# A change to a kernel

A Trainium2 kernel in Tile for eight cores. Each change is traced through the code before it is run; then its result is given, and at the end why.

## The inputs

From the reference program:

~~~python
kernel_name = 'mk_xattn_ffn_d1_seqx_r4_1f0990'
~~~

The reference program's inputs, by name, type and shape, before any split over the cores:

~~~text
x: bfloat16 [16, 256, 512]
ctx_2048: bfloat16 [16, 256, 512]
L0_xattn_Wq: bfloat16 [512, 512]
L0_xattn_bq: bfloat16 [512]
L0_xattn_Wk: bfloat16 [512, 512]
L0_xattn_bk: bfloat16 [512]
L0_xattn_Wv: bfloat16 [512, 512]
L0_xattn_bv: bfloat16 [512]
L0_xattn_Wo: bfloat16 [512, 512]
L0_xattn_bo: bfloat16 [512]
L0_ffn_gate_weight: bfloat16 [8, 512]
L0_ffn_gate_up_weights: bfloat16 [8, 704, 512]
L0_ffn_down_weights: bfloat16 [8, 512, 352]
L0_ffn_shared_gate_up: bfloat16 [1408, 512]
L0_ffn_shared_down: bfloat16 [512, 704]
~~~

## The kernel

This version passes the check below. Parts that the changes do not touch are left out, as marked.

~~~python
import concourse.bass as bass
import concourse.tile as tile
from concourse import mybir
from concourse.masks import make_identity
BF = mybir.dt.bfloat16
F32 = mybir.dt.float32
U32 = mybir.dt.uint32
ALU = mybir.AluOpType
ACTF = mybir.ActivationFunctionType
AX = mybir.AxisListType
R8 = ("core_a", "core_b", "hbm")
GROUPS = [list(range(8))]
NEG = -1.0e30
CAP = 128
NS = 8 * CAP
def input_shard_spec():
    return {
        "x": (R8, None, None),
        "ctx_2048": (R8, None, None),
        "L0_ffn_gate_up_weights": (R8, None, None),
        "L0_ffn_down_weights": (R8, None, None),
        "L0_ffn_shared_gate_up": (R8, None),
        "L0_ffn_shared_down": (R8, None),
    }
def kernel(tc, ins, outs):
    nc = tc.nc
    out = outs[0]
    D = 512
    x_d = ins["x"][:, :, :].rearrange("a s d -> (a s) d").rearrange("(t p) d -> p t d", p=128)
    c_d = ins["ctx_2048"][:, :, :].rearrange("a s d -> (a s) d").rearrange("(t p) d -> p t d", p=128)
    xs = [nc.dram_tensor("xs_scratch%d" % b, [NS, D], BF) for b in range(2)]
    ys = [nc.dram_tensor("ys_scratch%d" % b, [NS, D], BF) for b in range(2)]
    from contextlib import ExitStack
    with ExitStack() as es:
        const = es.enter_context(tc.sbuf_pool(name="const", bufs=1))
        wts = es.enter_context(tc.sbuf_pool(name="wts", bufs=1))
        sml = es.enter_context(tc.sbuf_pool(name="sml", bufs=2))
        psp = es.enter_context(tc.psum_pool(name="ps", bufs=2))
        work_cm = tc.sbuf_pool(name="work", bufs=2)
        work = work_cm.__enter__()
        early_cm = tc.sbuf_pool(name="early", bufs=1)
        early = early_cm.__enter__()
        big_cm = tc.psum_pool(name="psbig", bufs=1)
        bigp = big_cm.__enter__()
        ones = const.tile([128, 128], BF, name="ones")
        nc.vector.memset(ones[:], 1.0)
        ident = const.tile([128, 128], BF, name="ident")
        make_identity(nc, ident[:])
        ctx_sb = wts.tile([128, 4, D], BF, name="ctx_sb", tag="cx")
        x_sb = wts.tile([128, 4, D], BF, name="x_sb", tag="xx")
        wn = {n: early.tile([128, 4, D], BF, name="wn_" + n, tag="wn", bufs=3) for n in "kqvo"}
        dn_w = early.tile([128, 4, D], BF, name="dn_n", tag="wn", bufs=3)
        dn_n = dn_w[:].rearrange("p a b -> p (a b)")[:, 0:4 * 352].rearrange("p (c f) -> p c f", c=4)
        wsrc = {n: ins["L0_xattn_W" + n][:, :].rearrange("(c p) d -> p c d", p=128) for n in "kvqo"}
        gu_n = wts.tile([128, 6, D], BF, name="gu_n", tag="gs")
        sgu_n = early.tile([128, 2, D], BF, name="sgu_n")
        sd_n = early.tile([64, 704], BF, name="sd_n")
        gw_n = early.tile([8, D], BF, name="gw_n")
        brow = early.tile([128, 3, D], BF, name="brow")
        bo_bc = early.tile([128, D], BF, name="bo_bc")
# ... lines 61 to 79 left out
        nc.sync.dma_start(out=wn["o"][:], in_=wsrc["o"])
        nc.sync.dma_start(out=dn_n, in_=ins["L0_ffn_down_weights"][0, :, :].rearrange("(c p) f -> p c f", p=128))
        mhalf = const.tile([128, 2], F32, name="mhalf")
        nc.vector.memset(mhalf[:], -0.5)
        sel = const.tile([128, 4, 2, 16], BF, name="sel")
        nc.vector.memset(sel[:], 0.0)
        nc.gpsimd.affine_select(out=sel[:], in_=sel[:], pattern=[[0, 4], [-1, 2], [0, 16]],
                                compare_op=ALU.not_equal, fill=1.0, base=0, channel_multiplier=1)
        mneg = const.tile([128, 8, 2, 16], BF, name="mneg")
        nc.vector.memset(mneg[:], NEG)
        nc.gpsimd.affine_select(out=mneg[:], in_=mneg[:], pattern=[[0, 8], [-1, 2], [0, 16]],
                                compare_op=ALU.not_equal, fill=0.0, base=0, channel_multiplier=1)
        zrow = early.tile([128, D], BF, name="zrow")
        nc.vector.memset(zrow[:], 0.0)
        econst = const.tile([128, 2, 8], F32, name="econst")
        nc.vector.memset(econst[:], 2.718281828459045)
        upper = const.tile([128, 128], BF, name="upper")
        iota8 = const.tile([128, 8], F32, name="iota8")
        ebase = const.tile([128, 8], F32, name="ebase")
        def late_consts():
            nc.gpsimd.affine_select(out=upper[:], in_=ones[:], pattern=[[1, 128]],
                                    compare_op=ALU.is_gt, fill=0.0, base=0, channel_multiplier=-1)
            nc.gpsimd.iota(iota128[:], pattern=[[1, 128]], base=0, channel_multiplier=0, allow_small_or_imprecise_dtypes=True)
            nc.gpsimd.iota(iota8[:], pattern=[[1, 8]], base=0, channel_multiplier=0, allow_small_or_imprecise_dtypes=True)
            nc.gpsimd.iota(ebase[:], pattern=[[CAP, 8]], base=0, channel_multiplier=0, allow_small_or_imprecise_dtypes=True)
        flip = [0]
        def evac(o, i):
            flip[0] ^= 1
            if flip[0]:
                nc.vector.tensor_copy(o, i)
            else:
                nc.scalar.copy(o, i)
        def ln_stats(src, nm):
            st = sml.tile([128, 2, 6], F32, name="st" + nm)
            mv = sml.tile([128, 2, 2], F32, name="mv" + nm)
            rs = sml.tile([128, 2], F32, name="rs" + nm)
            for t in range(2):
                nc.vector.bn_stats(st[:, t], src[:, t])
            for t in range(2):
                nc.vector.bn_aggr(mv[:, t], st[:, t])
            nc.vector.tensor_scalar(out=rs[:], in0=mv[:, :, 1], scalar1=1e-5, scalar2=None, op0=ALU.add)
            nc.gpsimd.tensor_tensor(out=rs[:], in0=rs[:], in1=mhalf[:], op=ALU.pow)
            return mv, rs
        def ln_norm(dst, src, mr):
            mv, rs = mr
            for t in range(2):
                nc.vector.tensor_scalar(out=dst[:, t], in0=src[:, t], scalar1=mv[:, t, 0:1], scalar2=rs[:, t:t + 1],
                                        op0=ALU.subtract, op1=ALU.mult)
        def tok_T(src, dst, b):
            tp = psp.tile([128, 4, 2, 128], BF, name="tp", tag="tp")
            for t in range(2):
                for c in range(4):
                    nc.tensor.transpose(tp[:, c, t, :], src[:, t, c * 128:(c + 1) * 128], ident[:])
            return tp
        def w_T(src, dst, act=False):
            for c2 in range(2):
                tp = psp.tile([128, 2, 4, 128], BF, name="tp", tag="tp")
                for c in range(2):
                    for r in range(4):
                        nc.tensor.transpose(tp[:, c, r, :], src[:, r, (c2 * 2 + c) * 128:(c2 * 2 + c + 1) * 128], ident[:])
                (nc.vector.tensor_copy if act is None or (c2 and not act) else nc.scalar.copy)(dst[:, c2 * 2:c2 * 2 + 2, :], tp[:].rearrange("p c r k -> p c (r k)"))
        ctxT = early.tile([128, 4, D], BF, name="ctxT")
        ctxV = {}
        wT = {n: early.tile([128, 4, D], BF, name="wT_" + n, tag="wT", bufs=3) for n in "kqvo"}
        xnT = early.tile([128, 4, D], BF, name="xnT")
        KT = early.tile([128, 4, D], BF, name="KT")
        QT = early.tile([128, 4, D], BF, name="QT")
        V2 = early.tile([128, 4, D], BF, name="V2")
        x1 = wts.tile([128, 4, D], F32, name="x1")
        xn = early.tile([128, 4, D], BF, name="xn")
        def project(n, lhs, bias_idx):
            p = psp.tile([128, D], F32, name="mm", tag="mm")
            for c in range(4):
                nc.tensor.matmul(p[:], lhsT=lhs(c), rhs=wT[n][:, c, :], start=(c == 0), stop=(c == 3 and bias_idx is None))
            if bias_idx is not None:
                nc.tensor.matmul(p[:], lhsT=ones[:], rhs=brow[:, bias_idx, :], start=False, stop=True)
            return p
        def do_K(t):
            p = project("k", lambda c: ctxT[:, c, t * 128:(t + 1) * 128], 0)
            s = work.tile([128, D], BF, name="k_sb", tag="pj", bufs=3)
            nc.scalar.copy(s[:], p[:])
            nc.vector.transpose(KT[:, t, :].rearrange("p (q h) -> p h q", h=16), s[:])
        def do_Q(t):
            p = project("q", lambda c: xnT[:, c, t * 128:(t + 1) * 128], 2)
            s = work.tile([128, D], BF, name="q_sb", tag="pj", bufs=3)
            nc.scalar.copy(s[:], p[:])
            nc.vector.transpose(QT[:, t, :].rearrange("p (q h) -> p h q", h=16), s[:])
        def do_V(t):
            return do_V2(t, do_V1(t))
        def do_V1(t):
            p = project("v", lambda c: ctxV[t // 2][:, c, (t % 2) * 128:(t % 2 + 1) * 128], 1)
            s = work.tile([128, D], BF, name="v_sb", tag="vsb", bufs=2)
            nc.scalar.copy(s[:], p[:])
            return s
        def do_V2(t, s):
            vt = work.tile([128, D], BF, name="vt", tag="pj", bufs=3)
            nc.vector.transpose(vt[:], s[:])
            nc.vector.transpose(V2[:, t, :], vt[:].rearrange("p (g b s) -> p b s g", g=16, s=2))
        def ctx_T(b):
            tp = tok_T(ctx_sb[:, 2 * b:2 * b + 2], None, b)
            nc.vector.tensor_copy(ctxT[:, :, b * 256:(b + 1) * 256], tp[:].rearrange("p c t k -> p c (t k)"))
            ctxV[b] = early.tile([128, 4, 256], BF, name="ctxV", tag="ctxV", bufs=2)
            for t in range(2):
                nc.scalar.copy(ctxV[b][:, :, t * 128:(t + 1) * 128].rearrange("p c (g j e) -> p c g j e", j=4, g=4),
                               tp[:, :, t, :].rearrange("p c (j g e) -> p c g j e", j=4, g=4))
        def xn_T(b):
            tp = tok_T(xn[:, 2 * b:2 * b + 2], None, b)
            nc.scalar.copy(xnT[:, :, b * 256:(b + 1) * 256], tp[:].rearrange("p c t k -> p c (t k)"))
        S = bigp.tile([128, 4, 2, 256], F32, name="big", tag="big", bufs=1)
        def scores(b):
            for j in range(4):
                nc.tensor.matmul(S[:, j, b, :], lhsT=sel[:].rearrange("p c s h -> p (c s h)"),
                                 rhs=mneg[:].rearrange("p b s g -> p (b s g)"), start=True, stop=False, skip_group_check=True)
            for tt in range(2):
                t = b * 2 + tt
                for i in range(4):
                    for c in range(4):
                        for j in range(4):
                            o = (8 * c + 2 * i) * 16
                            nc.tensor.matmul(S[32 * c:32 * c + 32, j, b, tt * 128 + i * 32: tt * 128 + i * 32 + 32],
                                             lhsT=QT[32 * j:32 * j + 32, t, o:o + 32], rhs=KT[32 * j:32 * j + 32, t, o:o + 32],
                                             start=False, stop=True, skip_group_check=True,
                                             tile_position=(32 * j, 32 * c))
        def softmax_a(b):
            Sv = S[:, :, b, :].rearrange("p j (b k) -> p j b k", k=32)
            mx = sml.tile([128, 4, 8], F32, name="mx")
            nc.vector.tensor_reduce(out=mx[:], in_=Sv, axis=AX.X, op=ALU.max)
            nc.vector.tensor_tensor(out=Sv, in0=Sv, in1=mx[:].unsqueeze(3).to_broadcast([128, 4, 8, 32]), op=ALU.subtract)
            ex = work.tile([128, 4, 8, 32], BF, name="ex", bufs=2)
            nc.scalar.activation(ex[:], Sv, ACTF.Exp)
            return ex
        def softmax_b(ex):
            sm = sml.tile([128, 4, 8], F32, name="sm")
            nc.vector.tensor_reduce(out=sm[:], in_=ex[:], axis=AX.X, op=ALU.add)
            nc.vector.reciprocal(sm[:], sm[:])
            nc.vector.tensor_tensor(out=ex[:], in0=ex[:], in1=sm[:].unsqueeze(3).to_broadcast([128, 4, 8, 32]), op=ALU.mult)
        def softmax_c(ex):
            wt_ = work.tile([128, 4, 8, 32], BF, name="wgtT", bufs=1)
            nc.vector.transpose(wt_[:].rearrange("p j b k -> p (j b k)"), ex[:].rearrange("p j b k -> p (j b k)"))
            return wt_
        def av(b, wt_):
            for tt in range(2):
                t = b * 2 + tt
                v2 = V2[:, t, :].rearrange("p (b d) -> p b d", d=32)
                for i in range(4):
                    for j in range(4):
                        for c in range(4):
                            ov = S[32 * j:32 * j + 32, c, b, tt * 128:(tt + 1) * 128].rearrange("p (h e) -> p e h", h=16)
                            nc.tensor.matmul(ov[:, 2 * i:2 * i + 2, :],
                                             lhsT=v2[32 * c:32 * c + 32, j * 4 + i, :],
                                             rhs=wt_[32 * c:32 * c + 32, j, tt * 4 + i, :],
                                             start=True, stop=True, skip_group_check=True,
                                             tile_position=(32 * c, 32 * j))
            osb = work.tile([128, 2, 16, 4, 8], BF, name="osb", bufs=1)
            at = work.tile([128, 2, D], BF, name="at", bufs=1)
            for tt in range(2):
                nc.scalar.copy(osb[:, tt].rearrange("p h c e -> p c h e"),
                                   S[:, :, b, tt * 128:(tt + 1) * 128].rearrange("p c (h e) -> p c h e", h=16))
                nc.vector.transpose(at[:, tt], osb[:, tt].rearrange("p h c e -> p (h c e)"))
            return at
        def at_T(b, at):
            tp = psp.tile([128, 4, 2, 128], BF, name="tp", tag="tp")
            for t in range(2):
                for c in range(4):
                    nc.tensor.transpose(tp[:, c, t, :], at[:, t, c * 128:(c + 1) * 128], ident[:])
            atT = work.tile([128, 4, 2, 128], BF, name="atT", bufs=1)
            nc.scalar.copy(atT[:], tp[:])
            return atT
        def o_proj(b, atT):
            for t in range(2):
                p = project("o", lambda c: atT[:, c, t, :], None)
                nc.vector.tensor_tensor(out=x1[:, 2 * b + t, :], in0=p[:], in1=x1[:, 2 * b + t, :], op=ALU.add)
            return ln_stats(x1[:, 2 * b:2 * b + 2, :], "b")
        def o_norm(b, mr):
            ln_norm(h2[:, 2 * b:2 * b + 2, :], x1[:, 2 * b:2 * b + 2, :], mr)
        def h2_T(b):
            tp = psp.tile([128, 4, 2, 128], BF, name="tp", tag="tp")
            for t in range(2):
                for c in range(4):
                    nc.tensor.transpose(tp[:, c, t, :], h2[:, 2 * b + t, c * 128:(c + 1) * 128], ident[:])
            nc.scalar.copy(h2T[:, :, b * 256:(b + 1) * 256], tp[:].rearrange("p c t k -> p c (t k)"))
        guT = early.tile([128, 4, 704], BF, name="guT")
        dnT = early.tile([128, 3, D], BF, name="dnT")
        sguT = early.tile([128, 4, 176], BF, name="sguT")
        sdT = early.tile([128, 6, 64], BF, name="sdT")
        nc.vector.memset(dnT[0:32, 2, :], 0.0)
        nc.vector.memset(sdT[0:64, 5, :], 0.0)
        gwT = wts.tile([128, 4, 8], BF, name="gwT")
        a_gu = wts.tile([128, 8, 4 * 704], BF, name="a_gu")
        a_dn = wts.tile([128, 8, 3 * D], BF, name="a_dn")
        a_sgu = wts.tile([128, 4, 1408], BF, name="a_sgu")
        a_sd = wts.tile([128, 8, 6 * 64], BF, name="a_sd")
        def sgu_T():
            tp = psp.tile([128, 4, 176], BF, name="tp", tag="tp")
            for c in range(4):
                nc.tensor.transpose(tp[:, c, 0:128], sgu_n[:, 0, c * 128:(c + 1) * 128], ident[:])
                nc.tensor.transpose(tp[:, c, 128:176], sgu_n[0:48, 1, c * 128:(c + 1) * 128], ident[0:48, 0:48])
            nc.scalar.copy(sguT[:], tp[:])
        def gu_T():
            for c in range(4):
                tp = psp.tile([128, 704], BF, name="tp", tag="tp")
                for r in range(6):
                    pr = 128 if r < 5 else 64
                    nc.tensor.transpose(tp[:, r * 128:r * 128 + pr], gu_n[0:pr, r, c * 128:(c + 1) * 128], ident[0:pr, 0:pr])
                nc.scalar.copy(guT[:, c, :], tp[:])
        def dn_T():
            tp = psp.tile([128, 6, 64], BF, name="tp", tag="tp")
            for f in range(6):
                f0 = f * 128 if f < 5 else 576
                nc.tensor.transpose(tp[:, f, :], sd_n[:, f0:f0 + 128], ident[0:64, 0:64])
            nc.scalar.copy(sdT[:, 0:5, :], tp[:, 0:5, :])
            nc.scalar.copy(sdT[64:128, 5, :], tp[64:128, 5, :])
            for f, f0 in enumerate((0, 128, 224)):
                tp = psp.tile([128, 4, 128], BF, name="tp", tag="tp")
                for c in range(4):
                    nc.tensor.transpose(tp[:, c, :], dn_n[:, c, f0:f0 + 128], ident[:])
                tpv = tp[:].rearrange("p c k -> p (c k)")
                if f < 2:
                    nc.scalar.copy(dnT[:, f, :], tpv)
                else:
                    nc.scalar.copy(dnT[32:64, f, :], tpv[32:64])
                    nc.scalar.copy(dnT[64:128, f, :], tpv[64:128])
            tp = psp.tile([128, 4, 8], BF, name="tp", tag="tp")
            for c in range(4):
                nc.tensor.transpose(tp[:, c, :], gw_n[:, c * 128:(c + 1) * 128], ident[0:8, 0:8])
            nc.scalar.copy(gwT[:], tp[:])
        Mall = wts.tile([128, 4, 8], BF, name="Mall")
        idx_s = wts.tile([128, 8], U32, name="idx_s")
        idx_g = wts.tile([128, 8], U32, name="idx_g")
        wgt2 = wts.tile([128, 4, 2], F32, name="wgt2")
        lgs = wts.tile([128, 4, 8], F32, name="lgs")
        m8s = wts.tile([128, 4, 8], F32, name="m8s")
        okm = wts.tile([128, 4, 2], F32, name="okm")
        ohall = wts.tile([128, 4, 2, 8], F32, name="ohall")
        nmax = wts.tile([1, 2], F32, name="nmax")
        nmaxu = wts.tile([1, 1], U32, name="nmaxu")
        cntu = wts.tile([1, 2, 8], U32, name="cntu")
        rkl = wts.tile([128, 2, 2], F32, name="rkl")
        m6 = wts.tile([128, 2, 2], F32, name="m6")
        iota128 = wts.tile([128, 128], BF, name="iota128")
        last_dve = {}
        scat = [[], []]
        SYNC = mybir.DependencyInfo(mybir.DependencyClass.Sync, mybir.DependencyReason.DATA)
        def gating(b):
            ts_ = (2 * b, 2 * b + 1)
            lp = psp.tile([128, 2, 8], F32, name="mm", tag="mm")
            for k, t in enumerate(ts_):
                for c in range(4):
                    nc.tensor.matmul(lp[:, k, :], lhsT=h2T[:, c, t * 128:(t + 1) * 128], rhs=gwT[:, c, :], start=(c == 0), stop=(c == 3))
            lg = lgs[:, 2 * b:2 * b + 2, :]
            nc.vector.tensor_copy(lg, lp[:])
            ix = sml.tile([128, 2, 8], U32, name="ix")
            for k, t in enumerate(ts_):
                nc.vector.max(m8s[:, t, :], lgs[:, t, :])
            for k, t in enumerate(ts_):
                nc.vector.max_index(ix[:, k, :], m8s[:, t, :], lgs[:, t, :])
            ixf = sml.tile([128, 2, 2], F32, name="ixf")
            nc.vector.tensor_copy(ixf[:], ix[:, :, 0:2])
            oh = ohall[:, 2 * b:2 * b + 2]
            nc.vector.tensor_tensor(out=oh, in0=iota8[:].unsqueeze(1).unsqueeze(1).to_broadcast([128, 2, 2, 8]),
                                    in1=ixf[:].unsqueeze(3).to_broadcast([128, 2, 2, 8]), op=ALU.is_equal)
            nc.vector.tensor_tensor(out=Mall[:, 2 * b:2 * b + 2, :], in0=oh[:, :, 0, :], in1=oh[:, :, 1, :], op=ALU.add)
            return ixf
        def gating2(b, ixf):
            ts_ = (2 * b, 2 * b + 1)
            oh = ohall[:, 2 * b:2 * b + 2]
            rp = psp.tile([128, 3, 8], F32, name="mm", tag="mm")
            nc.tensor.matmul(rp[:, 0, :], lhsT=upper[:], rhs=Mall[:, 2 * b, :], start=True, stop=True)
            nc.tensor.matmul(rp[:, 1, :], lhsT=ones[:], rhs=Mall[:, 2 * b, :], start=True, stop=False)
            nc.tensor.matmul(rp[:, 1, :], lhsT=upper[:], rhs=Mall[:, 2 * b + 1, :], start=False, stop=True)
            nc.tensor.matmul(rp[:, 2, :], lhsT=ones[:], rhs=Mall[:, 2 * b, :], start=True, stop=False)
            nc.tensor.matmul(rp[:, 2, :], lhsT=ones[:], rhs=Mall[:, 2 * b + 1, :], start=False, stop=True)
            rk = sml.tile([128, 2, 8], F32, name="rk")
            nc.vector.tensor_tensor(out=rk[:], in0=rp[:, 0:2], in1=ebase[:].unsqueeze(1).to_broadcast([128, 2, 8]), op=ALU.add)
            if b == 1:
                nc.vector.tensor_scalar(out=m6[:], in0=ixf[:], scalar1=6.0, scalar2=None, op0=ALU.is_lt)
                nc.vector.tensor_tensor(out=rkl[:], in0=rk[:, :, 6:8], in1=ebase[:, 6:8].unsqueeze(1).to_broadcast([128, 2, 2]), op=ALU.subtract)
            cnt = sml.tile([1, 8], F32, name="cnt")
            nc.scalar.copy(cnt[:], rp[0:1, 2, :])
            pr = sml.tile([128, 2, 2, 8], F32, name="pr")
            nc.vector.tensor_tensor(out=pr[:], in0=oh, in1=rk[:].unsqueeze(2).to_broadcast([128, 2, 2, 8]), op=ALU.mult)
            sl = sml.tile([128, 2, 2], F32, name="sl")
            nc.vector.tensor_reduce(out=sl[:], in_=pr[:], axis=AX.X, op=ALU.add)
            r_ = sml.tile([128, 2, 2], F32, name="r_")
            nc.vector.scalar_tensor_tensor(out=r_[:], in0=ixf[:], scalar=-float(CAP), in1=sl[:], op0=ALU.mult, op1=ALU.add)
            ok = okm[:, 2 * b:2 * b + 2, :]
            nc.vector.tensor_scalar(out=ok, in0=r_[:], scalar1=float(CAP), scalar2=None, op0=ALU.is_lt)
            gi = idx_g[:, 4 * b:4 * b + 4].rearrange("p (k a) -> p k a", a=2)
            if b == 0:
                nc.vector.tensor_tensor(out=gi, in0=sl[:], in1=ok, op=ALU.mult)
            else:
                okg = sml.tile([128, 2, 2], F32, name="okg")
                nc.vector.tensor_tensor(out=okg[:], in0=ok, in1=m6[:], op=ALU.mult)
                nc.vector.tensor_tensor(out=gi, in0=sl[:], in1=okg[:], op=ALU.mult)
            ov = sml.tile([128, 2, 2], F32, name="ov")
            nc.vector.tensor_scalar(out=ov[:], in0=r_[:], scalar1=float(CAP), scalar2=100000.0, op0=ALU.is_ge, op1=ALU.mult)
            nc.vector.tensor_tensor(out=idx_s[:, 4 * b:4 * b + 4].rearrange("p (k a) -> p k a", a=2), in0=sl[:], in1=ov[:], op=ALU.add)
            for k, t in enumerate(ts_):
                for a in range(2):
                    col = 2 * t + a
                    sc = nc.gpsimd.indirect_dma_start(out=xs[b][:, :], out_offset=bass.IndirectOffsetOnAxis(ap=idx_s[:, col:col + 1], axis=0),
                                                      in_=h2[:, t, :], in_offset=None, bounds_check=NS - 1, oob_is_err=False)
                    tc.add_manual_dep(sc.ins, zf[b].ins.name, SYNC, reason="zero rows first")
                    for p_ in scat[b]:
                        tc.declare_no_dep(sc.ins, p_.ins, reason="slots are distinct rows")
                    scat[b].append(sc)
            nc.vector.tensor_scalar(out=cntu[:, b, :], in0=cnt[:], scalar1=16.0, scalar2=float(CAP), op0=ALU.max, op1=ALU.min)
            nc.vector.tensor_reduce(out=nmax[:, b:b + 1], in_=cnt[:], axis=AX.X, op=ALU.max)
            if b == 1:
                nc.vector.tensor_tensor(out=nmaxu[:], in0=nmax[:, 0:1], in1=nmax[:, 1:2], op=ALU.max)
        def gate_w(b, ee):
            ts2 = slice(2 * b, 2 * b + 2)
            wr = choice_weights_b(ee)
            nc.vector.tensor_tensor(out=wgt2[:, ts2], in0=wr[:], in1=okm[:, ts2], op=ALU.mult)
        def one_hot():
            w4 = sml.tile([128, 2, 2, 2], F32, name="w4")
            nc.vector.tensor_tensor(out=w4[:], in0=ohall[:, 2:4, :, 6:8], in1=wgt2[:, 2:4].unsqueeze(3).to_broadcast([128, 2, 2, 2]), op=ALU.mult)
            wl = sml.tile([128, 2, 2], F32, name="wl")
            nc.vector.tensor_tensor(out=wl[:], in0=w4[:, :, 0], in1=w4[:, :, 1], op=ALU.add)
            nc.vector.tensor_tensor(out=wgt2[:, 2:4], in0=wgt2[:, 2:4], in1=m6[:], op=ALU.mult)
            P = late.tile([128, 2, 2, 128], BF, name="P")
            for t in range(2):
                for q in range(2):
                    nc.vector.tensor_scalar(out=P[:, t, q], in0=iota128[:], scalar1=rkl[:, t, q:q + 1], scalar2=wl[:, t, q:q + 1],
                                            op0=ALU.is_equal, op1=ALU.mult)
            tp = psp.tile([128, 2, 2, 128], BF, name="tp", tag="tp")
            for t in range(2):
                for q in range(2):
                    nc.tensor.transpose(tp[:, t, q], P[:, t, q], ident[:])
            PT = late.tile([128, 2, 2, 128], BF, name="PT")
            nc.vector.tensor_copy(PT[:], tp[:])
            return PT
        def choice_weights_a(b, nm="ee"):
            ts2 = slice(2 * b, 2 * b + 2)
            ee = sml.tile([128, 2, 8], F32, name=nm)
            nc.vector.tensor_tensor(out=ee[:], in0=m8s[:, ts2], in1=m8s[:, ts2, 0:1].to_broadcast([128, 2, 8]), op=ALU.subtract)
            nc.gpsimd.tensor_tensor(out=ee[:], in0=econst[:], in1=ee[:], op=ALU.pow)
            return ee
        def choice_weights_b(ee):
            es_ = sml.tile([128, 2], F32, name="es")
            wr = sml.tile([128, 2, 2], F32, name="wr")
            nc.vector.tensor_reduce(out=es_[:], in_=ee[:], axis=AX.X, op=ALU.add)
            nc.vector.reciprocal(es_[:], es_[:])
            nc.vector.tensor_tensor(out=wr[:], in0=ee[:, :, 0:2], in1=es_[:].unsqueeze(2).to_broadcast([128, 2, 2]), op=ALU.mult)
            return wr
        def overflow(b):
            ts2 = slice(2 * b, 2 * b + 2)
            wr = choice_weights_b(choice_weights_a(b, "eeo"))
            no = sml.tile([128, 2, 2], F32, name="no")
            nc.vector.tensor_scalar(out=no[:], in0=okm[:, ts2], scalar1=-1.0, scalar2=1.0, op0=ALU.mult, op1=ALU.add)
            nc.vector.tensor_tensor(out=no[:], in0=no[:], in1=wr[:], op=ALU.mult)
            w8 = sml.tile([128, 2, 2, 8], F32, name="w8")
            nc.vector.tensor_tensor(out=w8[:], in0=ohall[:, ts2], in1=no[:].unsqueeze(3).to_broadcast([128, 2, 2, 8]), op=ALU.mult)
            cw = sml.tile([128, 2, 8], F32, name="cw")
            nc.vector.tensor_tensor(out=cw[:], in0=w8[:, :, 0], in1=w8[:, :, 1], op=ALU.add)
            for e in range(8):
                ad = sml.tile([128, 3, 256], BF, name="ad")
                for i, f0 in enumerate((0, 128, 224)):
                    p = psp.tile([128, 2, 256], F32, name="mm", tag="mm")
                    for k in range(2):
                        for c in range(4):
                            nc.tensor.matmul(p[:, k, :], lhsT=a_gu[:, e, c * 704 + 352 * k + f0:c * 704 + 352 * k + f0 + 128],
                                             rhs=h2T[:, c, b * 256:(b + 1) * 256], start=(c == 0), stop=(c == 3))
                    sg = sml.tile([128, 256], BF, name="sg", tag="sg", bufs=3)
                    nc.scalar.activation(sg[:], p[:, 0, :], ACTF.Silu)
                    nc.vector.tensor_tensor(out=ad[:, i, :], in0=p[:, 1, :], in1=sg[:], op=ALU.mult)
                for k in range(2):
                    pd = psp.tile([128, D], F32, name="mm", tag="mm")
                    for i in range(3):
                        nc.tensor.matmul(pd[:], lhsT=ad[:, i, k * 128:(k + 1) * 128], rhs=a_dn[:, e, i * D:(i + 1) * D],
                                         start=(i == 0), stop=(i == 2))
                    t = 2 * b + k
                    nc.vector.scalar_tensor_tensor(out=x1[:, t, :], in0=pd[:], scalar=cw[:, k, e:e + 1], in1=x1[:, t, :],
                                                   op0=ALU.mult, op1=ALU.add)
        sch = (0, 128, 256, 384, 512, 576)
        def shared_gu(b, i0=0, i1=6):
            for i, f0 in enumerate(sch):
                if not i0 <= i < i1:
                    continue
                p = psp.tile([128, 2, 256], F32, name="mm", tag="mm")
                for k in range(2):
                    for c in range(4):
                        nc.tensor.matmul(p[:, k, :], lhsT=a_sgu[:, c, 704 * k + f0:704 * k + f0 + 128],
                                         rhs=h2T[:, c, b * 256:(b + 1) * 256], start=(c == 0), stop=(c == 3))
                sg = sml.tile([128, 256], BF, name="sg", tag="sg", bufs=3)
                nc.scalar.activation(sg[:], p[:, 0, :], ACTF.Silu)
                nc.vector.tensor_tensor(out=sact[:, i, b * 256:(b + 1) * 256], in0=p[:, 1, :], in1=sg[:], op=ALU.mult)
        def load_xg(b):
            xg = late.tile([128, 8, D], BF, name="xg", tag="xg", bufs=1)
            for g in range(2):
                ld = nc.sync.dma_start(out=xg[:, 4 * g:4 * g + 4, :], in_=xs[b][g * 512:(g + 1) * 512, :].rearrange("(n p) d -> p n d", p=128))
                for p_ in scat[b]:
                    tc.add_manual_dep(ld.ins, p_.ins.name, SYNC, reason="all rows are in place")
            return xg
        def xg_T(xg, xgT, pair):
            tp = psp.tile([128, 4, 2, 128], BF, name="tp", tag="tp")
            for k in range(2):
                for c in range(4):
                    nc.tensor.transpose(tp[:, c, k, :], xg[:, 2 * pair + k, c * 128:(c + 1) * 128], ident[:])
            evac(xgT[:, :, pair * 256:(pair + 1) * 256], tp[:].rearrange("p c t k -> p c (t k)"))
        def slot_shapes(b):
            _, n = nc.values_load_multi_w_load_instructions(cntu[0:1, b, :], engines=[EV.PE], min_val=16, max_val=CAP,
                                                            skip_runtime_bounds_check_because="counts are clamped to 16..CAP")
            sr = [nc.tensor.shape_register(8 * b + e) for e in range(8)]
            for e in range(8):
                nc.tensor.move_shape([sr[e]], [[(1, n[e])]])
            return sr
        def routed_gu(pair, xgT, sr):
            for i, f0 in enumerate((0, 128, 224)):
                p = gup[(pair * 3 + i) % 2]
                for k in range(2):
                    for q in range(2):
                        e = 2 * pair + q
                        for c in range(4):
                            nc.tensor.matmul(p[:, k, q, :].shape_from_register(sr[e]),
                                             lhsT=a_gu[:, e, c * 704 + 352 * k + f0:c * 704 + 352 * k + f0 + 128],
                                             rhs=xgT[:, c, e * CAP:(e + 1) * CAP].shape_from_register(sr[e]), start=(c == 0), stop=(c == 3))
                sg = sml.tile([128, 256], BF, name="sg", tag="sg", bufs=3)
                nc.scalar.activation(sg[:], p[:, 0].rearrange("p q n -> p (q n)"), ACTF.Silu)
                nc.vector.tensor_tensor(out=actR[:, i, pair * 256:(pair + 1) * 256], in0=p[:, 1].rearrange("p q n -> p (q n)"), in1=sg[:], op=ALU.mult)
        def routed_down(b, pair, keep=False):
            yt = late.tile([128, 2, D], BF, name="yt", tag="yt", bufs=3)
            for q in range(2):
                e = 2 * pair + q
                pd = psp.tile([128, D], F32, name="mm", tag="mm") if keep else psf.tile([128, D], F32, name="pd", tag="pd")
                for i in range(3):
                    nc.tensor.matmul(pd[:], lhsT=actR[:, i, e * CAP:(e + 1) * CAP], rhs=a_dn[:, e, i * D:(i + 1) * D],
                                     start=(i == 0), stop=(i == 2))
                (nc.vector.tensor_copy if q else nc.scalar.copy)(yt[:, q, :], pd[:])
            if keep:
                return yt
            nc.sync.dma_start(out=ys[b][pair * 256:(pair + 1) * 256, :].rearrange("(m p) d -> p m d", p=128), in_=yt[:])
        def gathers(b):
            gt = [late.tile([128, D], BF, name="gt%d" % k, tag="gt%d" % k, bufs=1) for k in range(4)]
            for k in range(4):
                nc.gpsimd.indirect_dma_start(out=gt[k][:], out_offset=None, in_=ys[b][:, :],
                                             in_offset=bass.IndirectOffsetOnAxis(ap=idx_g[:, 4 * b + k:4 * b + k + 1], axis=0),
                                             bounds_check=NS - 1, oob_is_err=False)
            return gt
        def shared_down(b, last=False):
            pds = []
            for k in range(2):
                t = 2 * b + k
                pd = psf.tile([128, D], F32, name="pd", tag="pd")
                for i in range(6):
                    nc.tensor.matmul(pd[:], lhsT=sact[:, i, t * 128:(t + 1) * 128], rhs=a_sd[:, :, i * 64:(i + 1) * 64],
                                     start=(i == 0), stop=(i == 5 and not last))
                if not last:
                    nc.vector.tensor_tensor(out=x1[:, t, :], in0=pd[:], in1=x1[:, t, :], op=ALU.add)
                pds.append(pd)
            return pds
        def combine(b, gt, pds=None):
            for k in range(2):
                t = 2 * b + k
                for a in range(2):
                    o = ob[t][:] if a and pds is None else x1[:, t, :]
                    nc.vector.scalar_tensor_tensor(out=o, in0=gt[2 * k + a][:], scalar=wgt2[:, t, a:a + 1], in1=x1[:, t, :], op0=ALU.mult, op1=ALU.add)
            if pds is not None:
                for k in range(2):
                    t = 2 * b + k
                    nc.vector.tensor_tensor(out=ob[t][:], in0=pds[k][:], in1=x1[:, t, :], op=ALU.add)
        EV = mybir.EngineType
        with tc.manual_schedule(engines={EV.DVE, EV.Activation, EV.PE, EV.Pool, EV.SP}), \
                tc.collective(replica_groups=GROUPS, shared_outs=[a_sgu[:], a_gu[:], a_sd[:], a_dn[:]], sems=4) as cc:
            warm = psp.tile([128, D], F32, name="mm", tag="mm")
            for k in range(22):
                nc.tensor.matmul(warm[:, 0:128], lhsT=ones[:], rhs=ones[:], start=True, stop=True)
            ctx_T(0)
            for k in range(6):
                nc.tensor.matmul(warm[:, 0:128], lhsT=ones[:], rhs=ones[:], start=True, stop=True)
            mr = ln_stats(x_sb[:, 0:2], "a")
            w_T(wn["k"], wT["k"])
            ln_norm(xn[:, 0:2], x_sb[:, 0:2], mr)
            do_K(0)
            do_K(1)
            xn_T(0)
            w_T(wn["q"], wT["q"])
            late_consts()
            ctx_T(1)
            mr = ln_stats(x_sb[:, 2:4], "a")
            do_Q(0)
            do_Q(1)
            ln_norm(xn[:, 2:4], x_sb[:, 2:4], mr)
            w_T(wn["v"], wT["v"])
            scores(0)
            xn_T(1)
            sv0 = do_V1(0)
            ex0 = softmax_a(0)
            sv1 = do_V1(1)
            do_V2(0, sv0)
            softmax_b(ex0)
            wt0 = softmax_c(ex0)
            sgu_T()
            i0 = cc.remote_dma_broadcast_einops(a_sgu[:], sguT[:], remote_sem=cc.sems[0], repeat="R p c f -> S p c (R f)")
            gu_T()
            i1 = cc.remote_dma_broadcast_einops(a_gu[:], guT[:].rearrange("p c f -> p (c f)"), remote_sem=cc.sems[1], repeat="R p f -> S p R f")
            do_V2(1, sv1)
            do_K(2)
            do_K(3)
            at0 = av(0, wt0)
            for t in range(4):
                nc.gpsimd.tensor_tensor(out=x1[:, t, :], in0=x_sb[:, t, :], in1=bo_bc[:], op=ALU.add)
            do_Q(2)
            do_Q(3)
            atT0 = at_T(0, at0)
            w_T(wn["o"], wT["o"], act=None)
            dn_T()
            i2 = cc.remote_dma_broadcast_einops(a_dn[:], dnT[:].rearrange("p c f -> p (c f)"), remote_sem=cc.sems[2], repeat="R p f -> S p R f")
            i3 = cc.remote_dma_broadcast_einops(a_sd[:], sdT[:].rearrange("p c f -> p (c f)"), remote_sem=cc.sems[3], repeat="R p f -> S p R f")
            cc.wait_inc(cc.sems[0], i0, acquire=[a_sgu[:]])
            cc.wait_inc(cc.sems[1], i1, acquire=[a_gu[:]])
            cc.wait_inc(cc.sems[2], i2, acquire=[a_dn[:]])
            cc.wait_inc(cc.sems[3], i3, acquire=[a_sd[:]])
            mr0 = o_proj(0, atT0)
            scores(1)
            h2 = wts.tile([128, 4, D], BF, name="h2", tag="xx")
            h2T = wts.tile([128, 4, D], BF, name="h2T", tag="cx")
            sact = wts.tile([128, 6, D], BF, name="sact", tag="gs")
            zf = []
            for b in range(2):
                zf.append(nc.sync.dma_start(out=xs[b][:, :].rearrange("(n p) d -> p n d", p=128), in_=zrow[:].unsqueeze(1).to_broadcast([128, NS // 128, D])))
            sv2 = do_V1(2)
            o_norm(0, mr0)
            h2_T(0)
            ex1 = softmax_a(1)
            sv3 = do_V1(3)
            ixf0 = gating(0)
            gating2(0, ixf0)
            shared_gu(0, 0, 1)
            do_V2(2, sv2)
            shared_gu(0, 1, 2)
            do_V2(3, sv3)
            shared_gu(0, 2, 3)
            softmax_b(ex1)
            shared_gu(0, 3, 4)
            wt1 = softmax_c(ex1)
            at1 = av(1, wt1)
            shared_gu(0, 4, 6)
            atT1 = at_T(1, at1)
            mr1 = o_proj(1, atT1)
            big_cm.__exit__(None, None, None)
            early_cm.__exit__(None, None, None)
            work_cm.__exit__(None, None, None)
            late = es.enter_context(tc.tile_pool(name="late", bufs=1, reuse_waits="tile"))
            psf = es.enter_context(tc.tile_pool(name="psffn", bufs=2, space=bass.MemoryType.PSUM, reuse_waits="tile"))
            actR = late.tile([128, 3, NS], BF, name="actR")
            ob = [late.tile([128, D], BF, name="ob%d" % t) for t in range(4)]
            every = [late.tile([128, 8, D], BF, name="every%d" % t, tag="every%d" % t) for t in range(4)]
            o_d = out[:, :, :].rearrange("a s d -> (a s) d").rearrange("(r t p) d -> p r t d", r=8, p=128)
            gup = [psf.tile([128, 2, 2, 128], F32, name="gu%d" % k, tag="gu%d" % k, bufs=1) for k in range(2)]
            for k in range(2):
                nc.vector.memset(gup[k][:], 0.0)
            xg0 = load_xg(0)
            xgT0 = late.tile([128, 4, NS], BF, name="xgT", tag="xgT", bufs=2)
            xg_T(xg0, xgT0, 0)
            xg_T(xg0, xgT0, 1)
            sr0 = slot_shapes(0)
            o_norm(1, mr1)
            h2_T(1)
            routed_gu(0, xgT0, sr0)
            ixf1 = gating(1)
            xg_T(xg0, xgT0, 2)
            gating2(1, ixf1)
            routed_gu(1, xgT0, sr0)
            ee0 = choice_weights_a(0)
            ee1 = choice_weights_a(1)
            routed_down(0, 0)
            xg_T(xg0, xgT0, 3)
        n_big = nc.values_load(nmaxu[0:1, 0:1], min_val=0, max_val=256,
                               skip_runtime_bounds_check_because="a batch has 256 tokens, so no count is larger")
# ... lines 650 to 655 left out
        routed_down(0, 2)
        routed_down(0, 3)
        gt0 = gathers(0)
        xg1 = load_xg(1)
        sr1 = slot_shapes(1)
        shared_down(0)
        gate_w(0, ee0)
        gate_w(1, ee1)
        PT = one_hot()
        shared_gu(1)
        with tc.collective(replica_groups=GROUPS, shared_outs=[e[:] for e in every], sems=4) as cc:
            def send(t):
                inc = cc.remote_dma_broadcast_einops(every[t][:], ob[t][:], remote_sem=cc.sems[t], repeat="R p f -> S p R f")
                cc.wait_inc(cc.sems[t], inc, acquire=[every[t][:]])
                nc.sync.dma_start(out=o_d[:, :, t, :], in_=every[t][:])
            combine(0, gt0)
            send(0)
            send(1)
            xgT1 = late.tile([128, 4, NS], BF, name="xgT", tag="xgT", bufs=2)
            for k in range(4):
                xg_T(xg1, xgT1, k)
                routed_gu(k, xgT1, sr1)
                if k:
                    routed_down(1, k - 1)
            gt1 = gathers(1)
            pds = shared_down(1, last=True)
            ys_l = routed_down(1, 3, keep=True)
            for q in range(2):
                for k in range(2):
# ... lines 685 to 689 left out
~~~

## The check

Each version is built for the chip and then run in the instruction-level simulator with its race detector on. The run must end, and the outputs must be finite and agree with the reference within bounds. A version can fail by a data race, a semaphore race, a deadlock, NaN or inf, wrong values, a read of memory that it has not written, or a refusal by the build. The simulator fills memory that was never written with NaN and refuses most reads of bytes that still belong to an earlier tile. Tile gives a tile its slot at its first write; tiles of one tag take their slots in the order in which the code first writes them, while other ready work may be reordered; a deadlock over slots is found when the kernel is built. The race detector takes semaphore waits and drains, with what follows from them, as order. Queue order serves between TensorE's matmuls and transposes, except in the row-tile case below; on another engine it does not order a compute instruction's write after an earlier compute instruction's read, whatever the distance. It also counts as data races, when nothing orders them, two engines on one PSUM bank and 32-partition quadrant, reads included; two matmuls from different row tiles of one tiling mode into one bank and quadrant; and two Pool instructions in which different Q7 cores both read or both write the same 16 partitions, the cores being counted from each operand's start partition. A wait on an engine's compute instruction covers its earlier compute instructions. Most reads of SBUF or PSUM bytes last written under another tensor's name are refused, padding included.

## Change 1, to the kernel above

~~~diff
--- before.py
+++ after.py
@@ -109,7 +109,7 @@
                 nc.vector.tensor_copy(o, i)
             else:
                 nc.scalar.copy(o, i)
-        def ln_stats(src, nm):
+        def ln_stats(src, nm, power=True):
             st = sml.tile([128, 2, 6], F32, name="st" + nm)
             mv = sml.tile([128, 2, 2], F32, name="mv" + nm)
             rs = sml.tile([128, 2], F32, name="rs" + nm)
@@ -118,8 +118,11 @@
             for t in range(2):
                 nc.vector.bn_aggr(mv[:, t], st[:, t])
             nc.vector.tensor_scalar(out=rs[:], in0=mv[:, :, 1], scalar1=1e-5, scalar2=None, op0=ALU.add)
+            if power:
+                ln_pow(rs)
+            return mv, rs
+        def ln_pow(rs):
             nc.gpsimd.tensor_tensor(out=rs[:], in0=rs[:], in1=mhalf[:], op=ALU.pow)
-            return mv, rs
         def ln_norm(dst, src, mr):
             mv, rs = mr
             for t in range(2):
@@ -139,14 +142,16 @@
                         nc.tensor.transpose(tp[:, c, r, :], src[:, r, (c2 * 2 + c) * 128:(c2 * 2 + c + 1) * 128], ident[:])
                 (nc.vector.tensor_copy if act is None or (c2 and not act) else nc.scalar.copy)(dst[:, c2 * 2:c2 * 2 + 2, :], tp[:].rearrange("p c r k -> p c (r k)"))
         ctxT = early.tile([128, 4, D], BF, name="ctxT")
-        ctxV = {}
-        wT = {n: early.tile([128, 4, D], BF, name="wT_" + n, tag="wT", bufs=3) for n in "kqvo"}
+        xn = early.tile([128, 4, D], BF, name="xn")
         xnT = early.tile([128, 4, D], BF, name="xnT")
+        ctxV = {b: early.tile([128, 4, 256], BF, name="ctxV", tag="ctxV", bufs=2) for b in range(2)}
+        guT = early.tile([128, 4, 704], BF, name="guT")
+        sguT = early.tile([128, 4, 176], BF, name="sguT")
         KT = early.tile([128, 4, D], BF, name="KT")
         QT = early.tile([128, 4, D], BF, name="QT")
         V2 = early.tile([128, 4, D], BF, name="V2")
+        wT = {n: early.tile([128, 4, D], BF, name="wT_" + n, tag="wT", bufs=3) for n in "kqvo"}
         x1 = wts.tile([128, 4, D], F32, name="x1")
-        xn = early.tile([128, 4, D], BF, name="xn")
         def project(n, lhs, bias_idx):
             p = psp.tile([128, D], F32, name="mm", tag="mm")
             for c in range(4):
@@ -178,7 +183,6 @@
         def ctx_T(b):
             tp = tok_T(ctx_sb[:, 2 * b:2 * b + 2], None, b)
             nc.vector.tensor_copy(ctxT[:, :, b * 256:(b + 1) * 256], tp[:].rearrange("p c t k -> p c (t k)"))
-            ctxV[b] = early.tile([128, 4, 256], BF, name="ctxV", tag="ctxV", bufs=2)
             for t in range(2):
                 nc.scalar.copy(ctxV[b][:, :, t * 128:(t + 1) * 128].rearrange("p c (g j e) -> p c g j e", j=4, g=4),
                                tp[:, :, t, :].rearrange("p c (j g e) -> p c g j e", j=4, g=4))
@@ -205,7 +209,7 @@
             mx = sml.tile([128, 4, 8], F32, name="mx")
             nc.vector.tensor_reduce(out=mx[:], in_=Sv, axis=AX.X, op=ALU.max)
             nc.vector.tensor_tensor(out=Sv, in0=Sv, in1=mx[:].unsqueeze(3).to_broadcast([128, 4, 8, 32]), op=ALU.subtract)
-            ex = work.tile([128, 4, 8, 32], BF, name="ex", bufs=2)
+            ex = work.tile([128, 4, 8, 32], BF, name="ex", bufs=1)
             nc.scalar.activation(ex[:], Sv, ACTF.Exp)
             return ex
         def softmax_b(ex):
@@ -249,7 +253,7 @@
             for t in range(2):
                 p = project("o", lambda c: atT[:, c, t, :], None)
                 nc.vector.tensor_tensor(out=x1[:, 2 * b + t, :], in0=p[:], in1=x1[:, 2 * b + t, :], op=ALU.add)
-            return ln_stats(x1[:, 2 * b:2 * b + 2, :], "b")
+            return ln_stats(x1[:, 2 * b:2 * b + 2, :], "b", power=(b == 0))
         def o_norm(b, mr):
             ln_norm(h2[:, 2 * b:2 * b + 2, :], x1[:, 2 * b:2 * b + 2, :], mr)
         def h2_T(b):
@@ -258,11 +262,8 @@
                 for c in range(4):
                     nc.tensor.transpose(tp[:, c, t, :], h2[:, 2 * b + t, c * 128:(c + 1) * 128], ident[:])
             nc.scalar.copy(h2T[:, :, b * 256:(b + 1) * 256], tp[:].rearrange("p c t k -> p c (t k)"))
-        guT = early.tile([128, 4, 704], BF, name="guT")
-        dnT = early.tile([128, 3, D], BF, name="dnT")
-        sguT = early.tile([128, 4, 176], BF, name="sguT")
-        sdT = early.tile([128, 6, 64], BF, name="sdT")
-        nc.vector.memset(dnT[0:32, 2, :], 0.0)
+        dnT = wts.tile([128, 3, D], BF, name="dnT")
+        sdT = wts.tile([128, 6, 64], BF, name="sdT")
         nc.vector.memset(sdT[0:64, 5, :], 0.0)
         gwT = wts.tile([128, 4, 8], BF, name="gwT")
         a_gu = wts.tile([128, 8, 4 * 704], BF, name="a_gu")
@@ -433,7 +434,7 @@
             cw = sml.tile([128, 2, 8], F32, name="cw")
             nc.vector.tensor_tensor(out=cw[:], in0=w8[:, :, 0], in1=w8[:, :, 1], op=ALU.add)
             for e in range(8):
-                ad = sml.tile([128, 3, 256], BF, name="ad")
+                ad = sml.tile([128, 3, 256], BF, name="ad", bufs=1)
                 for i, f0 in enumerate((0, 128, 224)):
                     p = psp.tile([128, 2, 256], F32, name="mm", tag="mm")
                     for k in range(2):
@@ -466,11 +467,13 @@
                 nc.vector.tensor_tensor(out=sact[:, i, b * 256:(b + 1) * 256], in0=p[:, 1, :], in1=sg[:], op=ALU.mult)
         def load_xg(b):
             xg = late.tile([128, 8, D], BF, name="xg", tag="xg", bufs=1)
+            lds = []
             for g in range(2):
                 ld = nc.sync.dma_start(out=xg[:, 4 * g:4 * g + 4, :], in_=xs[b][g * 512:(g + 1) * 512, :].rearrange("(n p) d -> p n d", p=128))
+                lds.append(ld)
                 for p_ in scat[b]:
                     tc.add_manual_dep(ld.ins, p_.ins.name, SYNC, reason="all rows are in place")
-            return xg
+            return xg, lds
         def xg_T(xg, xgT, pair):
             tp = psp.tile([128, 4, 2, 128], BF, name="tp", tag="tp")
             for k in range(2):
@@ -575,21 +578,14 @@
             i1 = cc.remote_dma_broadcast_einops(a_gu[:], guT[:].rearrange("p c f -> p (c f)"), remote_sem=cc.sems[1], repeat="R p f -> S p R f")
             do_V2(1, sv1)
             do_K(2)
+            w_T(wn["o"], wT["o"])
             do_K(3)
             at0 = av(0, wt0)
             for t in range(4):
                 nc.gpsimd.tensor_tensor(out=x1[:, t, :], in0=x_sb[:, t, :], in1=bo_bc[:], op=ALU.add)
             do_Q(2)
+            atT0 = at_T(0, at0)
             do_Q(3)
-            atT0 = at_T(0, at0)
-            w_T(wn["o"], wT["o"], act=None)
-            dn_T()
-            i2 = cc.remote_dma_broadcast_einops(a_dn[:], dnT[:].rearrange("p c f -> p (c f)"), remote_sem=cc.sems[2], repeat="R p f -> S p R f")
-            i3 = cc.remote_dma_broadcast_einops(a_sd[:], sdT[:].rearrange("p c f -> p (c f)"), remote_sem=cc.sems[3], repeat="R p f -> S p R f")
-            cc.wait_inc(cc.sems[0], i0, acquire=[a_sgu[:]])
-            cc.wait_inc(cc.sems[1], i1, acquire=[a_gu[:]])
-            cc.wait_inc(cc.sems[2], i2, acquire=[a_dn[:]])
-            cc.wait_inc(cc.sems[3], i3, acquire=[a_sd[:]])
             mr0 = o_proj(0, atT0)
             scores(1)
             h2 = wts.tile([128, 4, D], BF, name="h2", tag="xx")
@@ -599,37 +595,50 @@
             for b in range(2):
                 zf.append(nc.sync.dma_start(out=xs[b][:, :].rearrange("(n p) d -> p n d", p=128), in_=zrow[:].unsqueeze(1).to_broadcast([128, NS // 128, D])))
             sv2 = do_V1(2)
+            ex1 = softmax_a(1)
             o_norm(0, mr0)
             h2_T(0)
-            ex1 = softmax_a(1)
             sv3 = do_V1(3)
             ixf0 = gating(0)
             gating2(0, ixf0)
+            dn_T()
+            do_V2(2, sv2)
+            do_V2(3, sv3)
             shared_gu(0, 0, 1)
-            do_V2(2, sv2)
+            softmax_b(ex1)
             shared_gu(0, 1, 2)
-            do_V2(3, sv3)
+            wt1 = softmax_c(ex1)
             shared_gu(0, 2, 3)
-            softmax_b(ex1)
-            shared_gu(0, 3, 4)
-            wt1 = softmax_c(ex1)
             at1 = av(1, wt1)
-            shared_gu(0, 4, 6)
+            shared_gu(0, 3, 5)
             atT1 = at_T(1, at1)
+            shared_gu(0, 5, 6)
             mr1 = o_proj(1, atT1)
             big_cm.__exit__(None, None, None)
             early_cm.__exit__(None, None, None)
             work_cm.__exit__(None, None, None)
             late = es.enter_context(tc.tile_pool(name="late", bufs=1, reuse_waits="tile"))
             psf = es.enter_context(tc.tile_pool(name="psffn", bufs=2, space=bass.MemoryType.PSUM, reuse_waits="tile"))
+            every = [None] * 4
+            for t in range(2):
+                every[t] = late.tile([128, 8, D], BF, name="every%d" % t)
+            ob = [late.tile([128, D], BF, name="ob%d" % t) for t in range(4)]
+            xg0, lds = load_xg(0)
+            z = nc.gpsimd.memset(dnT[0:32, 2, :], 0.0)
+            for ld in lds:
+                tc.add_manual_dep(z.ins, ld.ins.name, SYNC, reason="the rows come before the weights of the down projections")
+            i2 = cc.remote_dma_broadcast_einops(a_dn[:], dnT[:].rearrange("p c f -> p (c f)"), remote_sem=cc.sems[2], repeat="R p f -> S p R f")
+            i3 = cc.remote_dma_broadcast_einops(a_sd[:], sdT[:].rearrange("p c f -> p (c f)"), remote_sem=cc.sems[3], repeat="R p f -> S p R f")
+            cc.wait_inc(cc.sems[0], i0, acquire=[a_sgu[:]])
+            cc.wait_inc(cc.sems[1], i1, acquire=[a_gu[:]])
+            cc.wait_inc(cc.sems[2], i2, acquire=[a_dn[:]])
+            cc.wait_inc(cc.sems[3], i3, acquire=[a_sd[:]])
+            ln_pow(mr1[1])
             actR = late.tile([128, 3, NS], BF, name="actR")
-            ob = [late.tile([128, D], BF, name="ob%d" % t) for t in range(4)]
-            every = [late.tile([128, 8, D], BF, name="every%d" % t, tag="every%d" % t) for t in range(4)]
             o_d = out[:, :, :].rearrange("a s d -> (a s) d").rearrange("(r t p) d -> p r t d", r=8, p=128)
             gup = [psf.tile([128, 2, 2, 128], F32, name="gu%d" % k, tag="gu%d" % k, bufs=1) for k in range(2)]
             for k in range(2):
-                nc.vector.memset(gup[k][:], 0.0)
-            xg0 = load_xg(0)
+                nc.scalar.mul(gup[k][:].rearrange("p a b c -> p (a b c)"), x1[:, 0, :], 0.0)
             xgT0 = late.tile([128, 4, NS], BF, name="xgT", tag="xgT", bufs=2)
             xg_T(xg0, xgT0, 0)
             xg_T(xg0, xgT0, 1)
@@ -656,12 +665,14 @@
         routed_down(0, 2)
         routed_down(0, 3)
         gt0 = gathers(0)
-        xg1 = load_xg(1)
+        xg1, _ = load_xg(1)
         sr1 = slot_shapes(1)
         shared_down(0)
         gate_w(0, ee0)
         gate_w(1, ee1)
         PT = one_hot()
+        for t in (2, 3):
+            every[t] = late.tile([128, 8, D], BF, name="every%d" % t)
         shared_gu(1)
         with tc.collective(replica_groups=GROUPS, shared_outs=[e[:] for e in every], sems=4) as cc:
             def send(t):
~~~

### Trace

1. The diff, hunk by hunk.
 - `ln_stats` gains `power=True`, and the Pool `pow` moves into `ln_pow(rs)`.
 - The `early` tiles are declared in a new order, and both `ctxV` tiles are made up front (tag `ctxV`, bufs=2).
 - `ctx_T` loses its tile call.
 - `ex` goes from bufs=2 to 1.
 - `o_proj(1)` leaves out the power.
 - `dnT` and `sdT` move from `early` to `wts`, and the vector memset of `dnT[0:32, 2, :]` goes.
 - `ad` goes to bufs=1.
 - `load_xg` also returns its DMAs.
 - In the main sequence, `w_T(wn["o"])` goes between `do_K(2)` and `do_K(3)`, on ACT and DVE. `at_T(0)` precedes `do_Q(3)`. `dn_T()` moves from before `o_proj(0)` to after `gating2(0, ixf0)`. `softmax_a(1)` and the `shared_gu` pieces move.
 - i2, i3 and the four waits move past the pool exits, behind a Pool memset `z` that waits for the xg loads. `ln_pow(mr1[1])` follows them.
 - `every[0..1]` and `ob` come first in `late`, and `every[2..3]` are made later. `gup` is zeroed by `nc.scalar.mul` of `x1`.

2. `ln_pow`. Batch 0 and both "a" calls still run the power inside `ln_stats`. For batch 1, `ln_pow(mr1[1])` stands before `o_norm(1, mr1)`, and `mr1[1]` is `rs`, written by the `tensor_scalar` add. Tag `rsb` has two slots and two tiles, so nothing displaces it. Closed by the order of those two lines.

3. `ex` with one slot. `ex0` is last read by the transpose in `softmax_c(ex0)`, which stands before `sgu_T()`. `ex1` is first written in `softmax_a(1)`, after `scores(1)`. The release comes well before the new write. `ctxV[0]` and `ctxV[1]` take the tag's two slots, one each. No fault.

4. Does `w_T(wn["o"], wT["o"])` before `do_K(3)` deadlock over tag `wT` (bufs=3)? k, q and v hold the three slots. The o tile needs k's slot, last read by `do_K(3)`'s matmuls, which now stand after it.
 - On PE, the eight transposes of c2=0 fill one `tp` slot and the eight of c2=1 the other; neither needs the copies of this w_T. PE then reaches `do_K(3)`.
 - Its `mm` slot was last held by `do_V1(1)`, whose ACT copy is earlier in ACT order than the new copy. `ctxT` for t=3 was written by `ctx_T(1)`.
 - So PE finishes `do_K(3)`, k's slot falls free, and then the ACT copy (c2=0) and the DVE copy (c2=1) write `wT["o"]`. ACT's `k_sb` copy for t=3 comes after that.
 There is a wait but no cycle, since PE needs nothing from ACT behind the blocked copy.

5. `at_T(0)` before `do_Q(3)`: `at0` exists from `av(0, wt0)`. Its `tp` slot frees once the step 4 copies end. `do_Q(3)` reads `xnT` and `wT["q"]`, neither touched by it. `o_proj(0)` follows with `wT["o"]` written. Closed.

6. `softmax_a(1)` before `o_norm(0)`: it reads S of b=1, written by `scores(1)` just above. The order against `av(0)`'s copies in the same banks is fixed by tracked accesses to one tile. Nothing new is read.

7. `dn_T()` moved. What does it write, and who reads it? It writes `sdT`, `dnT[:, 0..1, :]` and `dnT[32:128, 2, :]`, and by its last line `nc.scalar.copy(gwT[:], tp[:])` it writes `gwT`. The first two are read by i2 and i3, now later still. `gwT` is read in `gating` by `rhs=gwT[:, c, :]`.
 - Old order: `dn_T()`, ..., `gating(0)`.
 - New order: `ixf0 = gating(0)`, `gating2(0, ixf0)`, `dn_T()`.
 So at `gating(0)`, k=0, c=0, the matmul takes [128, 8] of `gwT` as its moving operand before any printed write.

8. Is there another writer of `gwT`? It is declared as `gwT = wts.tile([128, 4, 8], BF, name="gwT")` after the `early` block; the left-out lines 61 to 79 stand before that declaration and cannot name this tile. The other gap, 650 to 655, comes after the collective. No diff hunk touches the body of `dn_T` or of `gating`: between the hunk that ends near `sdT` and the one at `ad`, the line offset stays at +1 (433 to 434), so there is no unseen insertion. The only write is the ACT copy, which is later in program order.
 Could scheduling put that copy first? A read traced before a write gives a write-after-read edge, which holds the copy behind the matmul. Nothing puts the copy ahead. The read is of bytes never written, on every schedule: 4 matmuls for t=0 and 4 for t=1.

9. What follows from it. With NaN in those bytes, `lp`, `m8s` and the slot indices `idx_s` would be spoiled, and the scatters after them. The first thing met is the read itself. `gwT` also has no slot before its first write, so the build could stumble on it; that is still the same read.

10. The rest, briefly. `z` on Pool writes `dnT[0:32, 2, :]`, while ACT writes only partitions 32 to 128 of that chunk, so the bytes are covered before i2. GpSimd writes SBUF here, which is legal. `z` waits on `lds`, which wait on `scat[0]`, issued earlier on Pool: no cycle. `a_sgu` is read by `shared_gu(0, 0, 1)` before `cc.wait_inc(cc.sems[0], i0, acquire=[a_sgu[:]])`, which now stands after `mr1 = o_proj(1, atT1)`.

11. That last point deserves its own check. `shared_gu(0, ...)` uses `lhsT=a_sgu[:, c, ...]`. In the old code the wait on sems[0] stood before it; in the new code all six pieces of `shared_gu(0)` precede the acquire. Peers write `a_sgu`, and no printed line orders the arrival before these reads. This is a second fault of the same sort (bytes not yet received, or a race), met after `gating(0)` in program order.

12. `nc.scalar.mul(gup[k]..., x1[:, 0, :], 0.0)`: 512 fp32 go into one bank, a 4-byte write from ScalarE, legal as the Trainium skill's PSUM page gives it. `x1` for t=0 is finite and written by `o_proj(0)`. Closed.

13. Weighing. The read of `gwT` in `gating(0)` before `dn_T()` is certain on every schedule and is met first. The early reads of `a_sgu` come second and may look like a race or an unwritten read. The forecast is a refused read of never-written memory, with NaN or a build complaint as the lesser alternatives.

Verdict before the run: it reads memory that it has not written, or goes out of bounds (chance of passing: 3 in 100).

### Result

The version read memory that it had not written, or went out of bounds.

~~~text
concourse.bass_interp.WorkerFailure: Worker process crashed during simulation: 1 (exit code 1), 2 (exit code 1), 3 (exit code 1), 4 (exit code 1), 5 (exit code 1), 7 (exit code 1)
Worker 1 raised RuntimeError: Attempt to read data for sbuf tensor gwT_191 (id: 46) accessed memory that's uninitialized
(The other workers' errors are in this exception's `raised`, and on stderr.)
~~~

## Trying a fix

Steps 7 and 8 found it: Worker 1's uninitialized `gwT_191` (id 46) is `gwT`, read in `gating(0)` ahead of `dn_T()`. The repair must transpose only `gw_n` earlier. Step 11's like slip is mended too: `a_sgu` needs its acquire declared before `shared_gu(0, 0, 1)`.

~~~diff
--- before.py
+++ after.py
@@ -301,4 +301,5 @@
                     nc.scalar.copy(dnT[32:64, f, :], tpv[32:64])
                     nc.scalar.copy(dnT[64:128, f, :], tpv[64:128])
+        def gw_T():
             tp = psp.tile([128, 4, 8], BF, name="tp", tag="tp")
             for c in range(4):
@@ -600,4 +601,5 @@
             h2_T(0)
             sv3 = do_V1(3)
+            gw_T()
             ixf0 = gating(0)
             gating2(0, ixf0)
@@ -605,4 +607,5 @@
             do_V2(2, sv2)
             do_V2(3, sv3)
+            cc.wait_inc(cc.sems[0], i0, acquire=[a_sgu[:]])
             shared_gu(0, 0, 1)
             softmax_b(ex1)
@@ -630,5 +633,4 @@
             i2 = cc.remote_dma_broadcast_einops(a_dn[:], dnT[:].rearrange("p c f -> p (c f)"), remote_sem=cc.sems[2], repeat="R p f -> S p R f")
             i3 = cc.remote_dma_broadcast_einops(a_sd[:], sdT[:].rearrange("p c f -> p (c f)"), remote_sem=cc.sems[3], repeat="R p f -> S p R f")
-            cc.wait_inc(cc.sems[0], i0, acquire=[a_sgu[:]])
             cc.wait_inc(cc.sems[1], i1, acquire=[a_gu[:]])
             cc.wait_inc(cc.sems[2], i2, acquire=[a_dn[:]])
~~~

The ACT copy in `gw_T()` now precedes all eight reads of `gwT` in `gating(0)`, and the reads of `a_sgu` wait for the count of i0, whose send needs nothing behind them. The `tp` tag keeps two slots and the same number of tiles; only their order changes, with each copy behind its transposes, so no cycle is seen. No space is added. The remaining risk is a fault in the later sends or the `late` tiles that the first refusal hid. Chance of passing: 80 in 100.

The patched version passed the check.

The run met no refused read of unwritten memory, no race and no deadlock in the patched version, on the paths it took; it was not run on a chip. The patch cures the fault and keeps the rest of `dn_T()` and its sends late. "The repair must transpose only `gw_n` earlier" is too strict: calling all of `dn_T()` before `gating(0)` would also write `gwT` in time, but would take back part of that move. The `cc.wait_inc` hunk was not tested alone.

## Why change 1 failed

A dependency follows traced order: a write traced after a read is at most held behind it, and the check refuses most reads of memory never written, this matmul's among them. Before the change, `dn_T()` stood above `gating(0)` and protected it.

For the second fault the rule is that `cc.wait_inc` by default executes nothing; of this core's reads and writes of a buffer in `acquire=`, only the later ones wait for the count. In the failing version `shared_gu(0)` therefore read `a_sgu` without waiting for the peers' pushes, which that run did not reach far enough to show.

The first fault would be real on a chip too: the router logits of batch 0 would come from leftover SBUF bytes, giving wrong slots and weights (not run).

The trace in hindsight. Steps 7 and 8 decided it: old and new call order, then the search for another writer of `gwT`. The run settles step 9's doubt whether the build would stumble first: the program was built and the simulator refused the read. Step 11's `a_sgu` fault is real by the code; the patched version does not have it, since the wait on `cc.sems[0]` now precedes every `shared_gu`.

One detail of step 8 is off: it calls lines 650 to 655 the other gap, but lines 685 to 689 are left out as well. Those stand in the second collective, long after `gating(0)`, so the step's conclusion holds. Step 8 leaned on the left-out lines 61 to 79, but justified it, as `gwT` is declared after them.

To carry over. When a helper that writes several tiles is moved later, list every tile it writes, the odd one at its end included, and find each one's first reader. When a `cc.wait_inc` moves, check that every read or write of its `acquire=` buffer that must wait for the count still comes after it.
